# A change to a kernel

A Trainium2 kernel in raw Bass. Each change is traced through the code before it is run; then its result is given, and at the end why.

## The inputs

From the reference program:

~~~python
kernel_name = 'mk_seq_postln_d1_jaxref_r4_dfec09'
_drawn_inputs = setup_inputs
def setup_inputs(seed: int=0):
    np.random.seed(seed)
    _w = jnp.asarray
    def _L0_attn_setup():
        import jax, jax.numpy as jnp
        import numpy as np
        B, T, C = (4, 512, 256)
        NUM_HEADS = 16
        OUT_DIM = 256
        HEAD_DIM = OUT_DIM // NUM_HEADS
        key = jax.random.key(seed)
        kx, kk, kq, kv, kp = jax.random.split(key, 5)
        return {'x': jax.random.normal(kx, (B, T, C), dtype=jnp.float32), 'W_key': jax.random.normal(kk, (OUT_DIM, C), dtype=jnp.float32), 'W_query': jax.random.normal(kq, (OUT_DIM, C), dtype=jnp.float32), 'W_value': jax.random.normal(kv, (OUT_DIM, C), dtype=jnp.float32), 'W_proj': jax.random.normal(kp, (OUT_DIM, OUT_DIM), dtype=jnp.float32)}
    _L0_attn_in = _L0_attn_setup()
    def _L0_ffn_setup():
        import jax, jax.numpy as jnp
        import numpy as np
        DIM = 256
        NUM_EXPERTS = 8
        HIDDEN = 1024
        CAP_FACTOR = 2.0
        B, S = (4, 512)
        key = jax.random.key(seed)
        ks = jax.random.split(key, 6)
        scale_r = 1.0 / np.sqrt(DIM)
        scale_1 = 1.0 / np.sqrt(DIM)
        scale_2 = 1.0 / np.sqrt(HIDDEN)
        return {'x': jax.random.normal(ks[0], (B, S, DIM), dtype=jnp.float32), 'router_w': jax.random.uniform(ks[1], (NUM_EXPERTS, DIM), jnp.float32, -scale_r, scale_r), 'w1': jax.random.uniform(ks[2], (NUM_EXPERTS, DIM, HIDDEN), jnp.float32, -scale_1, scale_1), 'b1': jax.random.uniform(ks[3], (NUM_EXPERTS, HIDDEN), jnp.float32, -scale_1, scale_1), 'w2': jax.random.uniform(ks[4], (NUM_EXPERTS, HIDDEN, DIM), jnp.float32, -scale_2, scale_2), 'b2': jax.random.uniform(ks[5], (NUM_EXPERTS, DIM), jnp.float32, -scale_2, scale_2)}
    _L0_ffn_in = _L0_ffn_setup()
    _d = {'L0_attn_x': _L0_attn_in['x'], 'L0_attn_W_key': _L0_attn_in['W_key'], 'L0_attn_W_query': _L0_attn_in['W_query'], 'L0_attn_W_value': _L0_attn_in['W_value'], 'L0_attn_W_proj': _L0_attn_in['W_proj'], 'L0_ffn_router_w': _L0_ffn_in['router_w'], 'L0_ffn_w1': _L0_ffn_in['w1'], 'L0_ffn_b1': _L0_ffn_in['b1'], 'L0_ffn_w2': _L0_ffn_in['w2'], 'L0_ffn_b2': _L0_ffn_in['b2']}
    _x0 = _d['L0_attn_x']
    _d['L0_attn_x'] = jax.random.normal(jax.random.fold_in(jax.random.key(seed), 1), (8, 512, 256), dtype=_x0.dtype)
    del _x0
    return _d
def setup_inputs(seed=0):
    import zlib
    import numpy as np
    out = dict(_drawn_inputs(seed))
    spreads = {}
    factors = {'L0_ffn_b1': 8.0, 'L0_ffn_b2': 8.0}
    for name, (base, spread) in spreads.items():
        noise = np.random.default_rng([zlib.crc32(name.encode()), seed]).standard_normal(out[name].shape)
        drawn = base * np.exp(spread * noise) if base else spread * noise
        out[name] = jnp.asarray(drawn.astype(out[name].dtype))
    for name, factor in factors.items():
        out[name] = (out[name] * factor).astype(out[name].dtype)
    return out
~~~

## The kernel

This version passes the check below. Parts that the changes do not touch are left out, as marked.

~~~python
import numpy as np
import concourse.bass as bass
from concourse import mybir
from contextlib import ExitStack
F32 = mybir.dt.float32
F32R = mybir.dt.float32r
BF16 = mybir.dt.bfloat16
I32 = mybir.dt.int32
U32 = mybir.dt.uint32
ALU = mybir.AluOpType
ACT = mybir.ActivationFunctionType
AX = mybir.AxisListType
P = 128
B, T, C = 8, 512, 256
H, D = 16, 16
E, HID = 8, 1024
CAP = int(T * 2.0 / E) + 1
KC = C // P
TT = T // P
KH = HID // P
PAIRS = H // 2
GROUPS = H // 4
VW = 32
BIG_NEG = -1.0e30
EPS = 1e-5
S_SCALE = float(C) ** -1 * float(D) ** -0.5
O_SCALE = float(C) ** -0.5 * float(C) ** -0.5
K_PARTS = (0, 0, 1, 1, 0, 2)
Q_PARTS = (0, 1, 0, 1, 2, 0)
BLOCKS = len(K_PARTS) + len(Q_PARTS)
KQ = len(K_PARTS) * D
KM = KQ + 3
ST_UNITS = (((0, 0, 0),), ((0, 1, 0), (0, 3, 384)), ((0, 2, 0), (1, 2, 256)), ((1, 0, 0),), ((1, 1, 0), (1, 3, 384)))
UP = len(ST_UNITS)
ST_AT = {(h, kb): (u, c) for u, unit in enumerate(ST_UNITS) for h, kb, c in unit}
N_UNITS = [(qb, h - heads + 1, heads) for h in range(H) for qb, heads in ((3, 1), (2, 1), (1, 2), (0, 4)) if (h + 1) % heads == 0]
NU = len(N_UNITS)
N_QUARTER = NU // 4
ST_RING, N_RING, PT_RING = 2, 3, 4
STAGES = (
# ... lines 41 to 75 left out
NAT_LEAD = 3
HH = H // 2
HALF = T // 2
B_AT = 64
EARLY = 6
ROUNDS = -(-CAP // 8)
PIECES = 4
CUT_AT = [(B - 1, 12 + 3 * piece) for piece in range(2 * PIECES)]
NEXT_CUT_AT, NEXT_LOW_AT = ((B, 1), (B, 12)), (B, 11)
PICK_AT = ((B - 2, 33), (B - 2, 35), (B, 3))
ROUND_AT = [(B - 1, place) for place in (11, 12, 14, 15, 17, 18, 20, 21, 23, 24, 26, 27, 29, 31, 33, 35, 37)]
STARTED = [(-2, stage, n) for stage in ("qk", "v", "stack") for n in range(4)]
STARTED += [(-1, "stack", 0), (-1, "nmcut", 0), (-1, "nm", 0)]
AV_PLACES = (4, 5, 6, 7)
BY_ACT = ("qk", "v", "nm", "ot")
BY_DVE = ("onorm", "proj", "pick", "picked")
# ... lines 92 to 136 left out
def numbers(stages):
    return {x: n for n, x in enumerate(x for x in steps() if x[0] in stages)}
def pick_round(nc, link, pool, best, at, r):
    src, eight = pool[r % 2], slice(8 * r, 8 * r + 8)
    link(nc.vector.max(best[:, eight], src[:, :]))
    link(nc.vector.max_index(at[:, eight], best[:, eight], src[:, :]))
    if r + 1 < ROUNDS:
        link(nc.vector.match_replace(pool[(r + 1) % 2][:, :], best[:, eight], src[:, :], -1.0))
def take_halves(nc, halves, scores, seqs):
    n = (seqs.stop - seqs.start) * E
    for half in range(2):
        yield nc.vector.tensor_copy(halves[:, :, half * B_AT:half * B_AT + n],
                                    scores[:, 2 * half:2 * half + 2, seqs, :].rearrange("p t b e -> p t (b e)"))
def put_halves(nc, ps, halves, n, ident):
    for t in range(2):
        ins = nc.tensor.transpose(ps[0:B_AT + n, t * P:(t + 1) * P], halves[:, t, 0:B_AT + n], ident[:, :])
    return ins
def turn_halves(nc, ps, best_f, best, n, ident):
    rows = B_AT + n
    for row, first, last, at in ((P, 0, 1, 0), (1, P, 0, 4 * n + B_AT)):
        for x, begin, col in ((best_f, first, 0), (best, first, n), (best, last, 3 * n), (best_f, last, 2 * n)):
            ins = nc.tensor.transpose(ps[0:row, at + col:at + col + rows], x[:, begin:begin + row], ident[0:rows, 0:rows])
    return ins
def piece_of(part, name, piece):
    if name == "w1":
        return part[:, piece * KC // PIECES, (piece % 2) * HID // 2:(piece % 2 + 1) * HID // 2]
    return part[:, piece * KH // PIECES:(piece + 1) * KH // PIECES, :]
def weight_parts(ahead, name, slot):
    m, n = (KC, HID) if name == "w1" else (KH, C)
    both = ahead[name][:, slot, :].bitcast(F32R).rearrange("p (i m n) -> p i m n", i=2, m=m)
    return both[:, 0, :, :], both[:, 1, :, :]
def attention(nc, block, both, ctx, xt_d, x_d, wqkv_d, wp_d, wpn_d, rw_d, x1_d, acc_d, ident, mirror, halves, scores, chosen, w1_d, w2_d, b1_d, ahead):
    def sb(name, shape, dt):
        return ctx.enter_context(nc.sbuf_tensor(name, shape, dt))
    def pb(name, shape, dt=F32):
        return ctx.enter_context(nc.psum_tensor(name, shape, dt))
    def sem(name):
        return both.enter_context(nc.semaphore(name))
# ... lines 175 to 205 left out
    half = sb("half", [P, TT], F32)
# ... lines 207 to 279 left out
    part_d = nc.dram_tensor("part_d", [2, 2, 3, 2, P, T], BF16).ap()
# ... lines 281 to 283 left out
    def is_first(stage, b):
        return stage in ("qk", "v") and b == 0
    def stage_bank(stage, b, n):
        return st_ps[act_no[(stage, b, n)] % ST_RING] if is_first(stage, b) else stage_ps[turn_no[(stage, b, n)] % 2]
    seen = {"x1_out": x1_out, "scored": scored, "left_in": left_in, "dve_free": dve_free, "dve_last": len(dve_no)}
    @block.sync
    def _(sp):
        def store_rows(b):
            sp.wait_ge(x1_ready, TT * (b + 1))
            for dst in (x1_d, acc_d):
                sp.dma_start(dst[b * T:(b + 1) * T, :].rearrange("(t p) n -> p t n", p=P), res[:, b % 2, :, :]).then_inc(x1_out, 16)
        seen["store_rows"] = store_rows
        def load_xt(b):
            sp.dma_start(xt[:, :, :], xt_d[:, b * T:(b + 1) * T].rearrange("(k p) n -> p k n", p=P)).then_inc(xt_in, 16)
        sp.dma_start(pt[:, 0, 0:3, :], wqkv_d.rearrange("(k p) n -> p k n", p=P)).then_inc(w_in, 16)
        load_xt(0)
        sp.dma_start(rw[:, :, :], rw_d.rearrange("(k p) n -> p k n", p=P)).then_inc(rw_in, 16)
        for stage, b, n in steps():
            if stage == "split" and b + 1 < B:
                sp.wait_ge(x_split, b + 1)
                load_xt(b + 1)
                if b == 0:
                    sp.dma_start(wpn[:, :, :], wpn_d.rearrange("(k p) n -> p k n", p=P)).then_inc(wpn_in, 16)
                    sp.dma_start(wp[:, :, 0:C], wp_d.rearrange("(k p) n -> p k n", p=P)).then_inc(wp_in, 16)
            elif stage == "res":
                if b >= 2:
                    sp.wait_ge(x1_out, 32 * (b - 1))
                sp.dma_start(res[:, b % 2, :, :], x_d[b * T:(b + 1) * T, :].rearrange("(t p) n -> p t n", p=P)).then_inc(res_in[b % 2], 16)
            elif stage == "qk":
                tile, which, half_ = 4 * b + n, n % 2, n // 2
                sp.wait_ge(qk_first, tile + 1)
                sp.wait_ge(qk_rest, tile + 1)
                if b >= 2:
                    sp.wait_ge(stack_in[half_][b % 2], 16 * BLOCKS * (b // 2))
                for part in range(3):
                    sp.dma_start(part_d[which, b % 2, part, half_, :, :], parts[:, tile % 2, part, :]).then_inc(parts_out[tile % 2], 16)
            elif stage == "stack":
                for parity in range(2):
                    sp.wait_ge(parts_out[parity], 48 * (2 * b + n + 1))
                if b >= 2:
                    sp.wait_ge(st_done, ((b - 2) * PAIRS + 4 * (n + 1)) * UP)
                for which, stack, blocks in ((0, qst, Q_PARTS), (1, kst, K_PARTS)):
                    for at, part in enumerate(blocks):
                        src = part_d[which, b % 2, part, n, :, :].rearrange("(h d) n -> d h n", d=D)
                        sp.dma_start(stack[at:KQ:len(blocks), b % 2, HH * n:HH * (n + 1), :], src).then_inc(stack_in[n][b % 2], 16)
                if (b, n) == (B - 1, 1):
                    sp.wait_ge(x_split, B)
                    sp.wait_ge(qk_rest, 4 * B)
                    sp.dma_start(ahead["b1"][:, :, :], b1_d.rearrange("p (e m) -> p e m", e=E)).then_inc(ahead["b1_in"], 16)
                    sp.dma_start(ahead["w1_raw"][:, :, :], w1_d[0].rearrange("(k p) n -> p k n", p=P)).then_inc(ahead["w1_in"], 16)
                    sp.dma_start(ahead["w2_raw"][:, :, :], w2_d[0].rearrange("(k p) n -> p k n", p=P)).then_inc(ahead["w2_in"], 16)
            elif stage == "picked":
                sp.wait_ge(left_out, 2)
                sp.dma_start(chosen["left_f"][0:EARLY, :], end_no[:, :]).then_inc(left_in, 16)
                sp.dma_start(chosen["left_gate"][0:EARLY, :], end_gate[:, :]).then_inc(left_in, 16)
            elif stage == "load":
                sp.wait_ge(ahead["w1_cut"], PIECES)
                sp.dma_start(ahead["w1_raw"][:, :, :], w1_d[1].rearrange("(k p) n -> p k n", p=P)).then_inc(ahead["w1_in"], 16)
                sp.wait_ge(ahead["w2_cut"], PIECES)
                sp.dma_start(ahead["w2_raw"][:, :, :], w2_d[1].rearrange("(k p) n -> p k n", p=P)).then_inc(ahead["w2_in"], 16)
            elif stage == "x1" and n == TT - 1 and b < B - 1:
                store_rows(b)
        sp.wait_ge(left_in, 32)
        sp.wait_ge(dve_ready, dve_no[("proj", B - 1, TT - 1)] + 1)
# ... lines 348 to 350 left out
        def link(ins):
            made[0] += 1
            ins.then_inc(pool_step, 1)
            pool.wait_ge(pool_step, made[0])
        link(nc.gpsimd.memset(ident[:, :], 0.0))
        link(nc.gpsimd.affine_select(out=ident[:, :], in_=ident[:, :], compare_op=ALU.not_equal, fill=1.0, base=0,
                                     pattern=[[-1, P]], channel_multiplier=1))
# ... lines 358 to 369 left out
        for stage, b, n in steps():
# ... lines 371 to 421 left out
        def finish_row(b, n):
            act.wait_ge(rstd_ready, b + 1)
            row = res[:, b % 2, n, :]
            nc.scalar.activation(row, row, ACT.Identity, bias=shift[:, n:n + 1], scale=rstd[:, n:n + 1]).then_inc(x1_ready, 1)
        def exponentials(b):
            act.wait_ge(lg_ready, b + 1)
            if b >= 1:
                act.wait_ge(scored, b)
            nc.scalar.activation(lge[:, :, :], lg[:, :, :], ACT.Exp).then_inc(lexp, 1)
        seen.update(finish_row=finish_row, exponentials=exponentials)
        for stage, b, n in steps():
# ... lines 433 to 496 left out
    def _(dve):
        made = [0]
        def link(ins):
            made[0] += 1
            ins.then_inc(dve_step, 1)
            dve.wait_ge(dve_step, made[0])
# ... lines 503 to 506 left out
        def logits(b):
            u = scores[:, :, b, :]
            dve.wait_ge(dve_free, dve_no[("proj", b, TT - 1)] + 1)
            link(nc.vector.tensor_reduce(out=lmax[:, :], in_=u, axis=AX.X, op=ALU.max))
            if b >= 1:
                dve.wait_ge(lexp, b)
            link(nc.vector.tensor_tensor(lg[:, :, :], u, lmax[:, :].unsqueeze(2).to_broadcast([P, TT, E]), ALU.subtract))
            dve.wait_ge(rstd_ready, b + 1)
            nc.vector.tensor_tensor(lg[:, :, :], lg[:, :, :], rstd[:, :].unsqueeze(2).to_broadcast([P, TT, E]), ALU.mult).then_inc(lg_ready, 1)
        def shares(b):
            dve.wait_ge(lexp, b + 1)
            link(nc.vector.tensor_reduce(out=lsum[:, :], in_=lge[:, :, :], axis=AX.X, op=ALU.add))
            link(nc.vector.reciprocal(linv[:, :], lsum[:, :]))
            nc.vector.tensor_tensor(scores[:, :, b, :], lge[:, :, :], linv[:, :].unsqueeze(2).to_broadcast([P, TT, E]), ALU.mult).then_inc(scored, 1)
        seen.update(logits=logits, shares=shares)
        for stage, b, n in steps():
# ... lines 523 to 616 left out
            elif stage == "joined":
# ... lines 618 to 629 left out
                nc.vector.tensor_tensor(chosen["tok_no"][:, 0:EARLY, :], no[:, :].rearrange("p (b e) -> p b e", b=EARLY),
                                        base_i[:, :].unsqueeze(2).to_broadcast([P, EARLY, E]), ALU.add).then_inc(dve_free, 1)
                a_no, a_by, b_no, b_by = (ends[:, at:at + early] for at in (0, early, 2 * early + B_AT, 3 * early + B_AT))
                nc.vector.tensor_tensor(end_side[:, :], a_by, b_by, ALU.is_ge).then_inc(dve_step, 1)
                nc.vector.tensor_tensor(end_gate[:, :], a_by, b_by, ALU.max).then_inc(left_out, 1)
                nc.vector.scalar_tensor_tensor(end_no[:, :], a_no, -float(HALF), b_no, ALU.add, ALU.subtract).then_inc(dve_step, 1)
                made[0] += 2
                dve.wait_ge(dve_step, made[0])
                link(nc.vector.tensor_tensor(end_no[:, :], end_no[:, :], end_side[:, :], ALU.mult))
                nc.vector.scalar_tensor_tensor(end_no[:, :], end_no[:, :], float(HALF), b_no, ALU.add, ALU.add).then_inc(left_out, 1)
            elif stage == "score" and b < B - 1:
                shares(b)
    @block.tensor
    def _(pe):
        pe.wait_ge(w_split, 1)
        for stage, b, n in steps():
# ... lines 646 to 759 left out
            elif stage == "pick":
                pe.wait_ge(scored, EARLY)
                pe.wait_ge(halved, 2)
                put_halves(nc, ps, halves, early, ident).then_inc(dve_ready, 1)
            elif stage == "picked":
                pe.wait_ge(best_ready, 1)
                turn_halves(nc, ps, best_f, best, early, ident).then_inc(dve_ready, 1)
            elif stage == "joined":
                pe.wait_ge(sides_in, 2)
                pe.wait_ge(bases, 3)
                nc.tensor.matmul(stage_bank("picked", b, n)[:, 0:2 * early], mirror[:, :], sides[:, 2 * early + B_AT:],
                                 start=True, stop=True).then_inc(mirrored, 1)
    return seen
LEFT = B
CHUNKS = ((0, 1, 2), (3, 4, 5), (6, 7, LEFT))
NC = len(CHUNKS)
LATE = B - EARLY
JOBS = [(0, 0), (0, 1), (1, 0), (1, 1), (0, 2), (1, 2)] + [(e, c) for e in range(2, E - 1) for c in range(NC)]
JOBS += [(E - 1, c) for c in (2, 0, 1)]
NQ = len(JOBS)
H_RING, Y_RING, TOK_RING, G_RING = 3, 2, 3, 3
TURN_AT, FETCH_AT = 6, 5
LO_BY_POOL = 2
PICKED_AT, JOINED_AT = (2, 1), (2, 2)
ROWS_AT, LAST_ROWS_AT = (-1, 3), (-1, 3)
ROUNDS_IN = (3, 8, 6)
DOWN_AT = (2, 5, 8)
def reach(tile):
    return EARLY * T if tile < EARLY else B * T
def rows_of(tile):
    return B if tile == LEFT else P
def job(q):
    e, c = JOBS[q]
    return e, CHUNKS[c], sum(rows_of(j) for j in CHUNKS[c])
FIRST_JOB = {e: min(q for q in range(NQ) if JOBS[q][0] == e) for e in range(E)}
LAST_JOB = {e: max(q for q in range(NQ) if JOBS[q][0] == e) for e in range(E)}
FINISH = [((NQ - 2, 0), "load", 6), ((NQ - 2, 1), "load", 7), ((NQ - 2, 4), "norm", 6), ((NQ - 2, 7), "norm", 7),
          ((NQ - 1, 0), "load", 0), ((NQ - 1, 1), "load", 1), ((NQ - 1, 3), "load", 2), ((NQ - 1, 4), "norm", 0),
          ((NQ - 1, 5), "load", 3), ((NQ - 1, 8), "load", 4), ((NQ - 1, 9), "load", 5)]
FINISH += [((NQ - 1, 9), "norm", b) for b in range(1, 6)]
FIN_NO = {b: n for n, b in enumerate(b for _, stage, b in FINISH if stage == "load")}
FIN_OWN = 4
def low_at(stage, e, piece):
    if e == 1:
        return -1, 4 + piece
    q, m = cut_at("cut1" if stage == "low1" else "cut2", e)
    m += (2 if stage == "low1" else 3) + piece
    return q + m // (KH + 2), m % (KH + 2)
def cut_at(stage, e):
    if stage == "cut1":
        return FIRST_JOB[e] - 2, 1
    return max(FIRST_JOB[e] - 2, LAST_JOB[e - 2] + 1 if e >= 2 else 0), 4
def expert_steps():
# ... lines 813 to 815 left out
    for q in range(-1, NQ):
        for m in range(KH + 2):
# ... lines 818 to 835 left out
            if (q, m) == JOINED_AT:
                yield "joined", 0, 0
            if m == (1 if q < 0 else TURN_AT + 2 if q + 2 == LAST_JOB[0] else TURN_AT) and q + 2 < NQ:
                yield "turn", q + 2, 0
            if m == FETCH_AT and TOK_RING <= q + 3 < NQ:
                yield "fetch", q + 3, 0
            if q >= 0 and m in DOWN_AT:
                yield "down", q, m // 3
            for e in range(1, E):
                for stage in ("low1", "low2") if e > 1 else ("low2",):
                    for piece in range(PIECES):
                        if (q, m) == low_at(stage, e, piece):
                            yield stage, e, piece
def adds_before():
    out = {}
    for q, (e, c) in enumerate(JOBS):
        for j in CHUNKS[c]:
            out[q, j] = {}
            for x in range(B + 1) if j == LEFT else (j, LEFT):
                adders = [JOBS[qq][0] for qq in range(q) if x in CHUNKS[JOBS[qq][1]]]
                out[q, j][x] = max([n + 1 for n, adder in enumerate(adders) if adder != e], default=0)
    return out
ADDS = adds_before()
def experts(nc, block, both, ctx, seen, x1_d, acc_d, w1_d, w2_d, b2_d, out_d, ident, mirror, halves, scores, chosen, ahead):
    def sb(name, shape, dt):
        return ctx.enter_context(nc.sbuf_tensor(name, shape, dt))
    def sem(name):
        return both.enter_context(nc.semaphore(name))
    late = LATE * E
    tok_no, gate, left_f, left_gate = (chosen[n] for n in ("tok_no", "gate", "left_f", "left_gate"))
# ... lines 866 to 885 left out
    tok = [ahead["tok0"], ahead["tok1"]] + [sb(f"tok{n}", [P, 3, C], F32) for n in range(2, TOK_RING)]
# ... lines 887 to 892 left out
    fin_own = sb("fin", [P, FIN_OWN, TT, C], F32)
    fin = [fin_own[:, n, :, :] for n in range(FIN_OWN)]
    for raw in (w1_raw[:, :, :].rearrange("p k n -> p (k n)"), w2_raw[:, :, :].rearrange("p m n -> p (m n)")):
        fin += [raw[:, n * TT * C:(n + 1) * TT * C].rearrange("p (t n) -> p t n", t=TT) for n in range(2)]
    stats2 = sb("stats2", [P, TT, 6], F32)
    mv2 = sb("mv2", [P, B, TT, 2], F32)
    ve2 = sb("ve2", [P, B, TT], F32)
    nmean = sb("nmean", [P, B, TT], F32)
    half2 = sb("half2", [P, TT], F32)
    rstd2 = sb("rstd2", [P, B, TT], F32)
    shift2 = sb("shift2", [P, B, TT], F32)
    tp_ps = [ctx.enter_context(nc.psum_tensor(f"tp_ps{n}", [P, T], F32)) for n in range(KC)]
    h_ps = [ctx.enter_context(nc.psum_tensor(f"h_ps{n}", [P, T], F32)) for n in range(H_RING)]
    y_ps = [ctx.enter_context(nc.psum_tensor(f"y_ps{n}", [P, T], F32)) for n in range(Y_RING)]
    pick_ps = ctx.enter_context(nc.psum_tensor("pick_ps", [P, T], F32))
    rows_ready = sem("rows_ready")
    rows_taken = sem("rows_taken")
    dve_step2 = sem("dve_step2")
    bases = sem("bases2")
    best_ready = sem("best_ready2")
    best_t = sem("best_t")
    left_in = sem("left_in2")
# ... lines 915 to 918 left out
    picked = sem("picked")
# ... lines 920 to 924 left out
    tp_done = sem("tp_done")
    tp_hi = sem("tp_hi")
    tp_lo = sem("tp_lo")
    h_done = sem("h_done")
    g_done = sem("g_done")
    g_hi, g_lo = sem("g_hi"), sem("g_lo")
    y_done = sem("y_done")
    y_out = sem("y_out")
    y_ready = sem("y_ready")
    added = [sem(f"added{n}") for n in range(B + 1)]
    fin_in = [sem(f"fin_in{n}") for n in range(B)]
    fin_step = sem("fin_step")
    fin_var, fin_rstd, fin_done = sem("fin_var"), sem("fin_rstd"), sem("fin_done")
    fin_out = sem("fin_out")
    @block.sync
    def _(sp):
        def load_w1(e):
            sp.wait_ge(w1_cut, PIECES * e)
            sp.dma_start(w1_raw[:, :, :], w1_d[e].rearrange("(k p) n -> p k n", p=P)).then_inc(w1_in, 16)
        def load_w2(e):
            sp.wait_ge(w2_cut, PIECES * e)
            sp.dma_start(w2_raw[:, :, :], w2_d[e].rearrange("(k p) n -> p k n", p=P)).then_inc(w2_in, 16)
        sp.dma_start(b2[:, :, :], b2_d.rearrange("e c -> (e c)").rearrange("(o n) -> o n", o=1).to_broadcast([P, E * C])).then_inc(b2_in, 16)
        load_w1(2)
        for stage, q, n in expert_steps():
            if stage == "lastrows":
                seen["store_rows"](B - 1)
            elif stage == "low1" and n == PIECES - 1 and q + 1 < E:
                load_w1(q + 1)
            elif stage == "low2" and n == PIECES - 1 and q + 1 < E:
                load_w2(q + 1)
            elif stage == "load":
                at = FIN_NO[q]
                sp.wait_ge(added[q], 16 * E)
                sp.wait_ge(added[LEFT], 16 * E)
                if at >= FIN_OWN:
                    sp.wait_ge(w1_cut, PIECES * E)
                    sp.wait_ge(w2_cut, PIECES * E)
                sp.dma_start(fin[at], acc_d[q * T:(q + 1) * T, :].rearrange("(t p) n -> p t n", p=P)).then_inc(fin_in[at], 16)
            elif stage == "joined":
                sp.wait_ge(left_out, 2)
                sp.dma_start(left_f[EARLY:B, :], end_no[:, :]).then_inc(left_in, 16)
                sp.dma_start(left_gate[EARLY:B, :], end_gate[:, :]).then_inc(left_in, 16)
        sp.wait_ge(fin_out, 16 * B)
    @block.gpsimd
    def _(pool):
        def choice(e, j):
            return left_no[:, e:e + 1] if j == LEFT else tok_no[:, j, e:e + 1]
        def gather(q):
            e, tiles, _ = job(q)
            if q >= TOK_RING:
                pool.wait_ge(tp_done, KC * (q - TOK_RING + 1))
            if LEFT in tiles:
                pool.wait_ge(picked, 2)
                pool.wait_ge(seen["x1_out"], 32 * B)
            for at, j in enumerate(tiles):
                nc.gpsimd.indirect_dma_start(tok[q % TOK_RING][0:rows_of(j), at, :], None, x1_d[0:reach(j), :],
                                             bass.IndirectOffsetOnAxis(ap=choice(e, j), axis=0)).then_inc(tok_in[q % TOK_RING], 16)
        nc.gpsimd.iota(base_i[:, :, :], pattern=[[T, LATE], [0, E]], base=EARLY * T + HALF, channel_multiplier=0).then_inc(bases, 1)
        nc.gpsimd.iota(lbase_i[:, :], pattern=[[0, E]], base=0, channel_multiplier=T).then_inc(bases, 1)
        nc.gpsimd.memset(half2[:, :], -0.5).then_inc(bases, 1)
        pool.wait_ge(seen["dve_free"], seen["dve_last"])
        gather(2)
        for stage, q, n in expert_steps():
            if stage == "fetch":
                gather(q)
            elif stage == "up" and q < LO_BY_POOL:
                _, _, cols = job(q)
                at = KH * q + n
                if q >= 2 and n == 0:
                    pool.wait_ge(y_done, 3 * (q - 1))
                pool.wait_ge(g_hi, at + 1)
                nc.gpsimd.tensor_tensor(h_lo[:, q % 2, n, 0:cols], g[:, at % G_RING, 0:cols],
                                        h_hi[:, q % 2, n, 0:cols].bitcast(F32), ALU.subtract).then_inc(g_lo, 1)
            elif stage == "down":
                e, tiles, _ = job(q)
                j = tiles[n]
                pool.wait_ge(y_ready, 3 * q + n + 1)
                for other, count in ADDS[q, j].items():
                    if count:
                        pool.wait_ge(added[other], 16 * count)
                nc.gpsimd.indirect_dma_start(acc_d[0:reach(j), :], bass.IndirectOffsetOnAxis(ap=choice(e, j), axis=0),
                                             y[0:rows_of(j), j, :], None, compute_op=ALU.add).then_inc(added[j], 16)
            elif stage == "norm":
                at = FIN_NO[q]
                pool.wait_ge(bases, 3)
                pool.wait_ge(fin_var, 2 * (at + 1))
                nc.gpsimd.tensor_tensor(rstd2[:, at, :], ve2[:, at, :], half2[:, :], ALU.pow).then_inc(fin_rstd, 1)
                pool.wait_ge(fin_rstd, 2 * at + 1)
                nc.gpsimd.tensor_tensor(shift2[:, at, :], nmean[:, at, :], rstd2[:, at, :], ALU.mult).then_inc(fin_rstd, 1)
    @block.scalar
    def _(act):
        for stage, q, n in expert_steps():
            if stage == "turn":
                _, _, cols = job(q)
                for k in range(KC):
                    act.wait_ge(tp_done, KC * q + k + 1)
                    if q >= TOK_RING:
                        act.wait_ge(h_done, KH * (q - TOK_RING + 1))
                    nc.scalar.activation(tt_hi[:, q % TOK_RING, k, 0:cols], tp_ps[k][:, 0:cols], ACT.Copy).then_inc(tp_hi, 1)
            elif stage == "up":
                e, _, cols = job(q)
                at = KH * q + n
                if at == 0:
                    act.wait_ge(ahead["b1_in"], 16)
                act.wait_ge(h_done, at + 1)
                if at >= G_RING:
                    act.wait_ge(g_lo, at - G_RING + 1)
                nc.scalar.activation(g[:, at % G_RING, 0:cols], h_ps[at % H_RING][:, 0:cols], ACT.Gelu,
                                     bias=b1[:, e, n:n + 1]).then_inc(g_done, 1)
                if q >= 2 and n == 0:
                    act.wait_ge(y_done, 3 * (q - 1))
                act.wait_ge(g_done, at + 1)
                nc.scalar.activation(h_hi[:, q % 2, n, 0:cols], g[:, at % G_RING, 0:cols], ACT.Copy).then_inc(g_hi, 1)
            elif stage in ("cut1", "cut2"):
                raw, hi, came, done = (w1_raw, w1_hi, w1_in, w1_top) if stage == "cut1" else (w2_raw, w2_hi, w2_in, w2_top)
                if q >= 2 and stage == "cut1":
                    act.wait_ge(h_done, KH * (LAST_JOB[q - 2] + 1))
                elif q >= 2:
                    act.wait_ge(y_done, 3 * (LAST_JOB[q - 2] + 1))
                act.wait_ge(came, 16 * (q + 1))
                nc.scalar.activation(hi[q % 2], raw[:, :, :], ACT.Copy).then_inc(done, PIECES)
            elif stage == "lastlog":
                seen["exponentials"](B - 1)
            elif stage == "lastrows":
                for t in range(TT):
                    seen["finish_row"](B - 1, t)
        def store(b, at):
            act.wait_ge(fin_done, TT * (at + 1))
            act.dma_start(out_d[b * T:(b + 1) * T, :].rearrange("(t p) n -> p t n", p=P), fin[at]).then_inc(fin_out, 16)
        for b, at in FIN_NO.items():
            act.wait_ge(fin_rstd, 2 * (at + 1))
            for t in range(TT):
                row = fin[at][:, t, :]
                nc.scalar.activation(row, row, ACT.Identity, bias=shift2[:, at, t:t + 1], scale=rstd2[:, at, t:t + 1]).then_inc(fin_done, 1)
            if at:
                store(last, at - 1)
            last = b
        store(last, B - 1)
    @block.vector
    def _(dve):
        made = [0]
        def link(ins):
            made[0] += 1
            ins.then_inc(dve_step2, 1)
            dve.wait_ge(dve_step2, made[0])
        for stage, q, n in expert_steps():
            if stage == "turn":
                _, _, cols = job(q)
                for k in range(KC):
                    dve.wait_ge(tp_hi, KC * q + k + 1)
                    nc.vector.tensor_tensor(tt_lo[:, q % TOK_RING, k, 0:cols], tp_ps[k][:, 0:cols],
                                            tt_hi[:, q % TOK_RING, k, 0:cols].bitcast(F32), ALU.subtract).then_inc(tp_lo, 1)
            elif stage == "lastlog":
                seen["logits"](B - 1)
# ... lines 1080 to 1083 left out
            elif stage == "round":
                if n == 0:
                    dve.wait_ge(rows_ready, 1)
                    nc.vector.tensor_copy(row_pool[0][:, :], pick_ps[0:both_halves, 0:HALF]).then_inc(rows_taken, 1)
                    dve.wait_ge(rows_taken, 1)
                pick_round(nc, link, row_pool, best, best_at, n)
                if n == ROUNDS - 1:
                    nc.vector.tensor_copy(best_f[:, :], best_at[:, :]).then_inc(best_ready, 1)
            elif stage == "picked":
                dve.wait_ge(best_t, 1)
                nc.vector.tensor_copy(sides[:, :], pick_ps[:, 0:4 * late + B_AT]).then_inc(sides_in, 1)
                nc.vector.tensor_copy(ends[:, :], pick_ps[0:1, 4 * late + B_AT:8 * late + 2 * B_AT]).then_inc(sides_in, 1)
            elif stage == "joined":
                second = [pick_ps[:, at * late:(at + 1) * late] for at in range(2)]
# ... lines 1098 to 1102 left out
                link(nc.vector.tensor_tensor(end_no[:, :], end_no[:, :], end_side[:, :], ALU.mult))
                nc.vector.scalar_tensor_tensor(end_no[:, :], end_no[:, :], float(HALF), b_no, ALU.add, ALU.add).then_inc(left_out, 1)
                dve.wait_ge(mirrored, 1)
                link(nc.vector.tensor_tensor(first_side[:, :], sides[:, late:2 * late], second[1], ALU.is_ge))
# ... lines 1107 to 1109 left out
                link(nc.vector.tensor_tensor(no[:, :], no[:, :], second[0], ALU.add))
                nc.vector.tensor_tensor(tok_no[:, EARLY:B, :], no[:, :].rearrange("p (b e) -> p b e", b=LATE), base_i[:, :, :], ALU.add).then_inc(picked, 1)
                dve.wait_ge(left_in, 32)
                dve.wait_ge(seen["left_in"], 32)
                nc.vector.tensor_tensor(left_no[:, :], left_f[:, :], lbase_i[:, :], ALU.add).then_inc(picked, 1)
            elif stage in ("low1", "low2"):
                name, raw, hi, lo, top, done = (("w1", w1_raw, w1_hi, w1_lo, w1_top, w1_cut) if stage == "low1" else
# ... lines 1117 to 1120 left out
            elif stage == "up" and q >= LO_BY_POOL:
# ... lines 1122 to 1125 left out
                if q == LO_BY_POOL and n == 0:
                    dve.wait_ge(g_lo, at)
                dve.wait_ge(g_hi, at + 1)
                nc.vector.tensor_tensor(h_lo[:, q % 2, n, 0:cols], g[:, at % G_RING, 0:cols],
                                        h_hi[:, q % 2, n, 0:cols].bitcast(F32), ALU.subtract).then_inc(g_lo, 1)
            elif stage == "down":
                e, tiles, _ = job(q)
                j, at = tiles[n], 3 * q + n
                rows, before = rows_of(j), sum(j in CHUNKS[c] for _, c in JOBS[:q])
                dve.wait_ge(y_done, at + 1)
                if at == 0:
                    dve.wait_ge(b2_in, 16)
                if before:
                    dve.wait_ge(added[j], 16 * before)
                nc.vector.tensor_tensor(y[0:rows, j, :], y_ps[at % Y_RING][0:rows, 0:C], b2[0:rows, e, :], ALU.add).then_inc(y_out, 1)
                dve.wait_ge(y_out, at + 1)
                by = left_gate[:, e:e + 1] if j == LEFT else gate[:, j, e:e + 1]
                nc.vector.tensor_scalar(y[0:rows, j, :], y[0:rows, j, :], by, None, ALU.mult).then_inc(y_ready, 1)
            elif stage == "norm":
                at = FIN_NO[q]
                dve.wait_ge(fin_in[at], 16)
                for t in range(TT):
                    nc.vector.bn_stats(stats2[:, t, :], fin[at][:, t, :]).then_inc(fin_step, 1)
                dve.wait_ge(fin_step, 2 * TT * at + TT)
                for t in range(TT):
                    nc.vector.bn_aggr(mv2[:, at, t, :], stats2[:, t, :]).then_inc(fin_step, 1)
                dve.wait_ge(fin_step, 2 * TT * (at + 1))
                nc.vector.tensor_scalar_add(ve2[:, at, :], mv2[:, at, :, 1], EPS).then_inc(fin_var, 1)
                nc.vector.tensor_scalar_mul(nmean[:, at, :], mv2[:, at, :, 0], -1.0).then_inc(fin_var, 1)
    @block.tensor
    def _(pe):
        for stage, q, n in expert_steps():
            e, tiles, cols = job(q) if stage in ("turn", "up", "down") else (0, (), 0)
            if stage == "turn":
                pe.wait_ge(tok_in[q % TOK_RING], 48 * (q // TOK_RING + 1))
                for k in range(KC):
                    if q:
                        pe.wait_ge(tp_lo, KC * (q - 1) + k + 1)
                    for at, j in enumerate(tiles):
                        rows = rows_of(j)
                        ins = nc.tensor.transpose(tp_ps[k][:, at * P:at * P + rows], tok[q % TOK_RING][0:rows, at, k * P:(k + 1) * P],
                                                  ident[0:rows, 0:rows])
                    ins.then_inc(tp_done, 1)
            elif stage == "rows":
                pe.wait_ge(seen["dve_free"], seen["dve_last"])
                pe.wait_ge(seen["scored"], B)
                pe.wait_ge(halved, 2)
                put_halves(nc, pick_ps, halves, late, ident).then_inc(rows_ready, 1)
            elif stage == "picked":
                pe.wait_ge(best_ready, 1)
                turn_halves(nc, pick_ps, best_f, best, late, ident).then_inc(best_t, 1)
            elif stage == "joined":
                pe.wait_ge(sides_in, 2)
                nc.tensor.matmul(pick_ps[:, 0:2 * late], mirror[:, :], sides[:, 2 * late + B_AT:],
                                 start=True, stop=True).then_inc(mirrored, 1)
            elif stage == "up":
                at = KH * q + n
                if n == 0:
                    pe.wait_ge(tp_hi, KC * (q + 1))
                    pe.wait_ge(tp_lo, KC * (q + 1))
                    pe.wait_ge(w1_cut, PIECES * (e + 1))
                if at >= H_RING:
                    pe.wait_ge(g_done, at - H_RING + 1)
                units = slice(n * P, (n + 1) * P)
                terms = [(w, x, k) for w, x in ((w1_hi, tt_hi), (w1_hi, tt_lo), (w1_lo, tt_hi)) for k in range(KC)]
                for i, (w, x, k) in enumerate(terms):
                    ins = nc.tensor.matmul(h_ps[at % H_RING][:, 0:cols], w[e % 2][:, k, units], x[:, q % TOK_RING, k, 0:cols],
                                           start=i == 0, stop=i == len(terms) - 1)
                ins.then_inc(h_done, 1)
            elif stage == "down":
                at, rows = 3 * q + n, rows_of(tiles[n])
                if n == 0:
                    pe.wait_ge(g_hi, KH * (q + 1))
                    pe.wait_ge(g_lo, KH * (q + 1))
                    pe.wait_ge(w2_cut, PIECES * (e + 1))
                if at >= Y_RING:
                    pe.wait_ge(y_out, at - Y_RING + 1)
                toks = slice(n * P, n * P + rows)
                terms = [(x, w, m) for m in range(KH) for x, w in ((h_hi, w2_hi), (h_lo, w2_hi), (h_hi, w2_lo))]
                for i, (x, w, m) in enumerate(terms):
                    ins = nc.tensor.matmul(y_ps[at % Y_RING][0:rows, 0:C], x[:, q % 2, m, toks], w[e % 2][:, m, :],
                                           start=i == 0, stop=i == len(terms) - 1)
                ins.then_inc(y_done, 1)
def build(nc, xt_d, x_d, wqkv_d, wp_d, wpn_d, rw_d, w1_d, b1_d, w2_d, b2_d, out_d):
    x1_d = nc.dram_tensor("x1", [B * T, C], F32).ap()
    acc_d = nc.dram_tensor("acc", [B * T, C], F32).ap()
    with ExitStack() as both:
        def sb(name, shape, dt):
            return both.enter_context(nc.sbuf_tensor(name, shape, dt))
        ident = sb("ident", [P, P], F32)
        mirror = sb("mirror", [P, P], F32)
        halves = sb("halves", [P, 2, P], F32)
        scores = sb("scores", [P, TT, B, E], F32)
        chosen = {
            "tok_no": sb("tok_no", [P, B, E], U32),
            "gate": sb("gate", [P, B, E], F32),
            "left_f": sb("left_f", [B, E], F32),
            "left_gate": sb("left_gate", [B, E], F32),
        }
        ahead = {
            "w1_raw": sb("w1_raw", [P, KC, HID], F32),
            "w2_raw": sb("w2_raw", [P, KH, C], F32),
            "tok0": sb("tok0", [P, 3, C], F32),
            "tok1": sb("tok1", [P, 3, C], F32),
            "w1": sb("w1_parts", [P, 2, 2 * KC * HID], F32),
            "w2": sb("w2_parts", [P, 2, 2 * KH * C], F32),
            "b1": sb("b1", [P, E, KH], F32),
            "b1_in": both.enter_context(nc.semaphore("b1_in")),
            "w1_top": both.enter_context(nc.semaphore("w1_top")),
            "w2_top": both.enter_context(nc.semaphore("w2_top")),
            "w1_cut": both.enter_context(nc.semaphore("w1_cut")),
            "w2_cut": both.enter_context(nc.semaphore("w2_cut")),
            "w1_in": both.enter_context(nc.semaphore("w1_in")),
            "w2_in": both.enter_context(nc.semaphore("w2_in")),
            "tok_in0": both.enter_context(nc.semaphore("tok_in0")),
            "tok_in1": both.enter_context(nc.semaphore("tok_in1")),
        }
        block = both.enter_context(nc.Block())
        with ExitStack() as ctx:
            seen = attention(nc, block, both, ctx, xt_d, x_d, wqkv_d, wp_d, wpn_d, rw_d, x1_d, acc_d, ident, mirror, halves, scores, chosen, w1_d, w2_d, b1_d, ahead)
        with ExitStack() as ctx:
            experts(nc, block, both, ctx, seen, x1_d, acc_d, w1_d, w2_d, b2_d, out_d, ident, mirror, halves, scores, chosen, ahead)
def kernel(L0_attn_x, L0_attn_W_key, L0_attn_W_query, L0_attn_W_value, L0_attn_W_proj,
# ... lines 1249 to 1267 left out
    args = [nc.dram_tensor(n, a.shape, mybir.dt.from_np(a.dtype), kind="ExternalInput").ap() for n, a in arrays.items()]
    out = nc.dram_tensor("out_0", (B * T, C), F32, kind="ExternalOutput").ap()
# ... lines 1270 to 1273 left out
~~~

## The check

Each version is built for the chip and then run in the instruction-level simulator with its race detector on. The run must end, and the outputs must be finite and agree with the reference within bounds. A version can fail by a data race, a semaphore race, a deadlock, NaN or inf, wrong values, a read of memory that it has not written, or a refusal by the build. The simulator fills memory that was never written with NaN and refuses most reads of bytes that still belong to an earlier tile.

## Change 1, to the kernel above

~~~diff
--- before.py
+++ after.py
@@ -784,6 +784,7 @@
 ROWS_AT, LAST_ROWS_AT = (-1, 3), (-1, 3)
 ROUNDS_IN = (3, 8, 6)
 DOWN_AT = (2, 5, 8)
+SHORT_DOWN_AT = (0, 1, 3)
 def reach(tile):
     return EARLY * T if tile < EARLY else B * T
 def rows_of(tile):
@@ -793,11 +794,16 @@
     return e, CHUNKS[c], sum(rows_of(j) for j in CHUNKS[c])
 FIRST_JOB = {e: min(q for q in range(NQ) if JOBS[q][0] == e) for e in range(E)}
 LAST_JOB = {e: max(q for q in range(NQ) if JOBS[q][0] == e) for e in range(E)}
-FINISH = [((NQ - 2, 0), "load", 6), ((NQ - 2, 1), "load", 7), ((NQ - 2, 4), "norm", 6), ((NQ - 2, 7), "norm", 7),
-          ((NQ - 1, 0), "load", 0), ((NQ - 1, 1), "load", 1), ((NQ - 1, 3), "load", 2), ((NQ - 1, 4), "norm", 0),
-          ((NQ - 1, 5), "load", 3), ((NQ - 1, 8), "load", 4), ((NQ - 1, 9), "load", 5)]
-FINISH += [((NQ - 1, 9), "norm", b) for b in range(1, 6)]
-FIN_NO = {b: n for n, b in enumerate(b for _, stage, b in FINISH if stage == "load")}
+ON_CHIP = CHUNKS[JOBS[NQ - 1][1]]
+FINISH = [((NQ - 2, 0), "load", 6), ((NQ - 2, 1), "load", 7)] + [((NQ - 2, 2), "load", b) for b in ON_CHIP]
+FINISH += [((NQ - 2, 4), "norm", 6), ((NQ - 2, 7), "norm", 7)]
+FINISH += [((NQ - 2, 8), "load", b) for b in (0, 1, 2)]
+FINISH += [((NQ - 1, 0), "norm", 0), ((NQ - 1, 4), "norm", 1)]
+ON_CHIP_AT = [((NQ - 2, 0), "spot", b) for b in ON_CHIP]
+ON_CHIP_AT += [((NQ - 1, 7), "spread", ON_CHIP[0]), ((NQ - 1, 8), "spread", ON_CHIP[1]), ((NQ - 1, 8), "spread", ON_CHIP[2])]
+ON_CHIP_AT += [((NQ - 1, 8), "norm", b) for b in (2,) + ON_CHIP]
+NORMS = [b for _, stage, b in FINISH + ON_CHIP_AT if stage == "norm"]
+FIN_NO = {b: n for n, b in enumerate(NORMS)}
 FIN_OWN = 4
 def low_at(stage, e, piece):
     if e == 1:
@@ -839,8 +845,12 @@
                 yield "turn", q + 2, 0
             if m == FETCH_AT and TOK_RING <= q + 3 < NQ:
                 yield "fetch", q + 3, 0
-            if q >= 0 and m in DOWN_AT:
-                yield "down", q, m // 3
+            down_at = SHORT_DOWN_AT if q == NQ - 2 else DOWN_AT
+            if q >= 0 and m in down_at:
+                yield "down", q, down_at.index(m)
+            for at, stage, b in ON_CHIP_AT:
+                if (q, m) == at:
+                    yield stage, b, 0
             for e in range(1, E):
                 for stage in ("low1", "low2") if e > 1 else ("low2",):
                     for piece in range(PIECES):
@@ -901,10 +911,14 @@
     half2 = sb("half2", [P, TT], F32)
     rstd2 = sb("rstd2", [P, B, TT], F32)
     shift2 = sb("shift2", [P, B, TT], F32)
+    place = sb("place", [P, T], F32)
+    spot_no = sb("spot_no", [P, len(ON_CHIP)], F32)
+    spots = [buf[:, :, :].rearrange("p a c -> p (a c)")[:, 0:T] for buf in tok]
     tp_ps = [ctx.enter_context(nc.psum_tensor(f"tp_ps{n}", [P, T], F32)) for n in range(KC)]
     h_ps = [ctx.enter_context(nc.psum_tensor(f"h_ps{n}", [P, T], F32)) for n in range(H_RING)]
     y_ps = [ctx.enter_context(nc.psum_tensor(f"y_ps{n}", [P, T], F32)) for n in range(Y_RING)]
     pick_ps = ctx.enter_context(nc.psum_tensor("pick_ps", [P, T], F32))
+    spread_ps = [tp_ps, [pick_ps, h_ps[0]], [h_ps[1], h_ps[2]]]
     rows_ready = sem("rows_ready")
     rows_taken = sem("rows_taken")
     dve_step2 = sem("dve_step2")
@@ -936,6 +950,8 @@
     fin_step = sem("fin_step")
     fin_var, fin_rstd, fin_done = sem("fin_var"), sem("fin_rstd"), sem("fin_done")
     fin_out = sem("fin_out")
+    placed, spotted = sem("placed"), sem("spotted")
+    spread_done, spread_in = sem("spread_done"), sem("spread_in")
     @block.sync
     def _(sp):
         def load_w1(e):
@@ -955,7 +971,7 @@
                 load_w2(q + 1)
             elif stage == "load":
                 at = FIN_NO[q]
-                sp.wait_ge(added[q], 16 * E)
+                sp.wait_ge(added[q], 16 * (E - 1 if q in ON_CHIP else E))
                 sp.wait_ge(added[LEFT], 16 * E)
                 if at >= FIN_OWN:
                     sp.wait_ge(w1_cut, PIECES * E)
@@ -965,7 +981,12 @@
                 sp.wait_ge(left_out, 2)
                 sp.dma_start(left_f[EARLY:B, :], end_no[:, :]).then_inc(left_in, 16)
                 sp.dma_start(left_gate[EARLY:B, :], end_gate[:, :]).then_inc(left_in, 16)
-        sp.wait_ge(fin_out, 16 * B)
+        for half in range(2):
+            rows = slice(half * TT // 2, (half + 1) * TT // 2)
+            sp.wait_ge(fin_done, TT * (B - 1) + (half + 1) * TT // 2)
+            sp.dma_start(out_d[NORMS[-1] * T:(NORMS[-1] + 1) * T, :].rearrange("(t p) n -> p t n", p=P)[:, rows, :],
+                         fin[B - 1][:, rows, :]).then_inc(fin_out, 16)
+        sp.wait_ge(fin_out, 16 * (B + 1))
     @block.gpsimd
     def _(pool):
         def choice(e, j):
@@ -996,7 +1017,9 @@
                 pool.wait_ge(g_hi, at + 1)
                 nc.gpsimd.tensor_tensor(h_lo[:, q % 2, n, 0:cols], g[:, at % G_RING, 0:cols],
                                         h_hi[:, q % 2, n, 0:cols].bitcast(F32), ALU.subtract).then_inc(g_lo, 1)
-            elif stage == "down":
+            elif stage == "spot" and q == ON_CHIP[0]:
+                nc.gpsimd.iota(place[:, :].bitcast(I32), pattern=[[1, T]], base=0, channel_multiplier=0).then_inc(placed, 1)
+            elif stage == "down" and q < NQ - 1:
                 e, tiles, _ = job(q)
                 j = tiles[n]
                 pool.wait_ge(y_ready, 3 * q + n + 1)
@@ -1056,11 +1079,10 @@
             act.wait_ge(fin_rstd, 2 * (at + 1))
             for t in range(TT):
                 row = fin[at][:, t, :]
-                nc.scalar.activation(row, row, ACT.Identity, bias=shift2[:, at, t:t + 1], scale=rstd2[:, at, t:t + 1]).then_inc(fin_done, 1)
+                total = spread_ps[-1][t // 2][:, t % 2 * C:(t % 2 + 1) * C] if b == ON_CHIP[-1] else row
+                nc.scalar.activation(row, total, ACT.Identity, bias=shift2[:, at, t:t + 1], scale=rstd2[:, at, t:t + 1]).then_inc(fin_done, 1)
             if at:
-                store(last, at - 1)
-            last = b
-        store(last, B - 1)
+                store(NORMS[at - 1], at - 1)
     @block.vector
     def _(dve):
         made = [0]
@@ -1138,14 +1160,37 @@
                 if before:
                     dve.wait_ge(added[j], 16 * before)
                 nc.vector.tensor_tensor(y[0:rows, j, :], y_ps[at % Y_RING][0:rows, 0:C], b2[0:rows, e, :], ALU.add).then_inc(y_out, 1)
+                if q == NQ - 1:
+                    continue
                 dve.wait_ge(y_out, at + 1)
                 by = left_gate[:, e:e + 1] if j == LEFT else gate[:, j, e:e + 1]
                 nc.vector.tensor_scalar(y[0:rows, j, :], y[0:rows, j, :], by, None, ALU.mult).then_inc(y_ready, 1)
+            elif stage == "spot":
+                n, e = ON_CHIP.index(q), JOBS[NQ - 1][0]
+                dve.wait_ge(tp_done, KC * NQ)
+                if n == 0:
+                    dve.wait_ge(placed, 1)
+                    link(nc.vector.tensor_copy(place[:, :], place[:, :].bitcast(I32)))
+                link(nc.vector.tensor_scalar_add(spot_no[:, n:n + 1], tok_no[:, q, e:e + 1], -float(q * T)))
+                nc.vector.tensor_scalar(spots[n], place[:, :], spot_no[:, n:n + 1], gate[:, q, e:e + 1], ALU.is_equal, ALU.mult).then_inc(spotted, 1)
+            elif stage == "spread" and q != ON_CHIP[-1]:
+                n, at = ON_CHIP.index(q), FIN_NO[q]
+                dve.wait_ge(fin_in[at], 16)
+                for half in range(2):
+                    rows = fin[at][:, 2 * half:2 * half + 2, :].rearrange("p t n -> p (t n)")
+                    dve.wait_ge(spread_done, TT * n + 2 * half + 2)
+                    nc.vector.tensor_tensor(rows, spread_ps[n][half][:, :], rows, ALU.add).then_inc(spread_in, 1)
             elif stage == "norm":
                 at = FIN_NO[q]
                 dve.wait_ge(fin_in[at], 16)
+                if q in ON_CHIP[:-1]:
+                    dve.wait_ge(spread_in, 2 * (ON_CHIP.index(q) + 1))
                 for t in range(TT):
-                    nc.vector.bn_stats(stats2[:, t, :], fin[at][:, t, :]).then_inc(fin_step, 1)
+                    rows = fin[at][:, t, :]
+                    if q == ON_CHIP[-1]:
+                        dve.wait_ge(spread_done, TT * (len(ON_CHIP) - 1) + t // 2 * 2 + 2)
+                        rows = spread_ps[-1][t // 2][:, t % 2 * C:(t % 2 + 1) * C]
+                    nc.vector.bn_stats(stats2[:, t, :], rows).then_inc(fin_step, 1)
                 dve.wait_ge(fin_step, 2 * TT * at + TT)
                 for t in range(TT):
                     nc.vector.bn_aggr(mv2[:, at, t, :], stats2[:, t, :]).then_inc(fin_step, 1)
@@ -1195,17 +1240,38 @@
             elif stage == "down":
                 at, rows = 3 * q + n, rows_of(tiles[n])
                 if n == 0:
-                    pe.wait_ge(g_hi, KH * (q + 1))
-                    pe.wait_ge(g_lo, KH * (q + 1))
                     pe.wait_ge(w2_cut, PIECES * (e + 1))
+                    if q < NQ - 2:
+                        pe.wait_ge(g_hi, KH * (q + 1))
+                        pe.wait_ge(g_lo, KH * (q + 1))
                 if at >= Y_RING:
                     pe.wait_ge(y_out, at - Y_RING + 1)
                 toks = slice(n * P, n * P + rows)
                 terms = [(x, w, m) for m in range(KH) for x, w in ((h_hi, w2_hi), (h_lo, w2_hi), (h_hi, w2_lo))]
                 for i, (x, w, m) in enumerate(terms):
+                    if n == 0 and q >= NQ - 2 and i % 3 == 0:
+                        pe.wait_ge(g_hi, KH * q + m + 1)
+                        pe.wait_ge(g_lo, KH * q + m + 1)
                     ins = nc.tensor.matmul(y_ps[at % Y_RING][0:rows, 0:C], x[:, q % 2, m, toks], w[e % 2][:, m, :],
                                            start=i == 0, stop=i == len(terms) - 1)
                 ins.then_inc(y_done, 1)
+            elif stage == "spread":
+                n = ON_CHIP.index(q)
+                if n == 0:
+                    pe.wait_ge(tp_lo, KC * NQ)
+                    pe.wait_ge(g_done, KH * NQ)
+                    pe.wait_ge(picked, 2)
+                pe.wait_ge(spotted, n + 1)
+                summed = q == ON_CHIP[-1]
+                if summed:
+                    pe.wait_ge(fin_in[FIN_NO[q]], 16)
+                for t in range(TT):
+                    bank = spread_ps[n][t // 2][:, t % 2 * C:(t % 2 + 1) * C]
+                    if summed:
+                        nc.tensor.matmul(bank, ident[:, :], fin[FIN_NO[q]][:, t, :], start=True, stop=False)
+                    if t == 0:
+                        pe.wait_ge(y_out, 3 * (NQ - 1) + n + 1)
+                    nc.tensor.matmul(bank, spots[n][:, t * P:(t + 1) * P], y[:, q, :], start=not summed, stop=True).then_inc(spread_done, 1)
 def build(nc, xt_d, x_d, wqkv_d, wp_d, wpn_d, rw_d, w1_d, b1_d, w2_d, b2_d, out_d):
     x1_d = nc.dram_tensor("x1", [B * T, C], F32).ap()
     acc_d = nc.dram_tensor("acc", [B * T, C], F32).ap()
~~~

### Trace

1. The diff, in order.
 - Schedule constants: `SHORT_DOWN_AT`, `ON_CHIP`, a new `FINISH`, `ON_CHIP_AT`, `NORMS`, and `FIN_NO` numbered by norms.
 - `expert_steps`: other slots for "down", new stages "spot" and "spread", late "norm".
 - Buffers: `place` (2 KiB a partition), `spot_no`, and views `spots` over `tok` and `spread_ps` over `tp_ps`, `pick_ps`, `h_ps`.
 - Semaphores `placed`, `spotted`, `spread_done`, `spread_in`.
 - sync: the load threshold and two half stores at the end.
 - gpsimd: an iota, and no scatter for the last job.
 - scalar: the last batch is read from PSUM, with new store numbering.
 - vector: spot, spread, norm changes, and no gate multiply for the last job.
 - tensor: finer waits in down, plus the spread matmuls.

2. Numbers. `JOBS` has 6 + 15 + 3 = 24 entries: job 21 is (7,2), 22 is (7,0), 23 is (7,1). `ON_CHIP` = (3,4,5). `NORMS` = 6,7,0,1,2,3,4,5, so `FIN_NO` gives batch 3 number 5, batch 4 number 6, batch 5 number 7, batch 2 number 4. Norm steps arrive as (22,4), (22,7), (23,0), (23,4), then four at (23,8), in `FIN_NO` order. The cumulative `fin_step` and `fin_rstd` counts therefore agree. The lines of `expert_steps` that yield "up" and the `FINISH` entries are left out. The visible turn of q+2 at q, and down q waiting for all of h, imply up q+1 at (q,m).

3. Loads. Batches 3, 4, 5 wait `added[q]` >= 112. Seven jobs hold each before job 23, and job 23 no longer scatters, so 112 is the final value, not a partial one. `added[LEFT]` >= 128 covers the leftover rows. Buffers 4..7 lie over w1_raw and w2_raw, and both cuts must reach 32 first; the cuts for expert 7 fall in steps 19 to 20. Could scatters of job 22 collide with these loads? Tiles 0..2 hold row numbers of their own batches, so the bytes differ. The earlier load of batch 0 beside scatters of job 23 was the same kind of disjointness. Batches 0..2 wait 128, which job 22's scatters supply.

4. Short down. PE at (22,0) issues down 22 n=0, waiting `g_hi`, `g_lo` >= 176+m+1 before each m. These come from the ups of job 22, all issued in step 21. At n=1, `y_out` >= 66; at n=2, `y_out` >= 67, which DVE gives in its down n=0. Job 23's first h write (slot 1) waits `y_done` >= 66, i.e. job 21 finished reading slot 1. Job 22 uses slot 0. The later n reuse h values already waited for. For job 23 the counts run 185..192. No cycle appears whichever of up and down comes first inside a slot.

5. Spot. DVE waits `tp_done` >= 48, the last transposes of job 23, issued at (21,6). Those required every `tok_in`, so no gather is writing tok and no transpose is reading it: the overwrite by `spots` is ordered. The view is 512 of 768 elements. `placed` comes from pool at (22,0) after its down 22 n=0, which waits `y_ready` >= 67. DVE produces that in its own down n=0, yielded before "spot" in the same slot. No deadlock. The iota writes int32, then `tensor_copy` converts in place under `link`. `spot_no` goes through `link` before it is a pointer scalar, which matters because the Trainium skill's VectorE page says an unwaited same-engine scalar is read stale. Both pointer scalars, `spot_no` and `gate`, are F32, so they have the same dtype, as that page requires.

6. Is `tok_no` for batches 3..5 visible to DVE? It was written with an increment of `dve_free`. Pool waited for that, gathered, PE waited `tok_in`, and DVE waited `tp_done`. The chain is complete. The values are absolute rows under 4096, so subtracting q*512 gives 0..511 exactly.

7. Spread arithmetic. lhsT is slots x tokens, holding gate where the token matches, and rhs is y without gate but with b2. The output row p of block t is token t*128+p, the layout of fin. The 128 slots of a batch name distinct tokens, and the 129th goes through LEFT. The value equals the removed gate multiply and scatter-add. The dtype of y is declared in a left-out line; spots, ident and fin are F32.

8. Banks. Batch 3 uses tp_ps; PE waits `tp_lo` >= 48, and each `tp_lo` followed `tp_hi`, so both readers are done. Batch 4 uses pick_ps and h_ps[0], and batch 5 uses h_ps[1], h_ps[2]. `g_done` >= 192 closes all Gelu reads and `picked` >= 2 closes the selection reads. y_ps is separate. In one bank, t=0 covers columns 0:256 and t=1 covers 256:512, each with start=True. Does the second start spoil the first? The PSUM page says it clears bits, not data, and the first group is already complete, including for batch 5, where ident then spots finishes before the next start. No accumulation is left open.

9. Reader against writer in a bank. DVE for batch 3 waits `spread_done` >= 2 then 4; for batch 4, 6 then 8. bn_stats for batch 5 waits 10 for t=0,1 and 12 for t=2,3. Each value means the matmuls of both blocks of that bank have landed, since matmuls complete in order, and PE then does not write that bank again. ACT reads h_ps[1] and h_ps[2] after `fin_rstd` >= 16, which follows all bn_stats, so DVE and ACT do not meet there. ACT then overwrites fin[7], whose PE reads ended before `spread_done` 12.

10. y hazards. For job 23, DVE writes y[:, 3..5] after `added` >= 112, so the old scatters have read it. PE waits `y_out` >= 70, 71, 72 before the product. DVE's (23,7) spread needs only 70 and fin_in[5], while PE issues spread 3 before down n=2. PE's down n=2 needs `y_out` >= 70, already due. DVE's down n=2 comes before spread 4, so 72 arrives and batch 5 proceeds. No circle. The skipped `y_ready` increments had one consumer, pool's down, now guarded by `q < NQ - 1`.

11. In-place add for batches 3 and 4: one input PSUM, one SBUF. The norm waits `spread_in` >= 2 then 4. Batch 5 is never added in fin; instead PE adds fin[7] through ident after fin_in[7], and both stats and the final activation read the total.

12. Stores. ACT stores numbers 0..6, seven times 16. SP stores number 7 in two halves after `fin_done` >= 30 and 32, two times 16. Total 144 = 16*(B+1), the final wait. Each batch goes out once.

13. Space. PSUM stays 2+3+2+1 = 8 banks. SBUF grows about 2 KiB; several allocations are left out, so no total can be formed. Four more semaphores; the full count is likewise not visible.

14. Weighing. The riskiest new access is the matmul into h_ps and pick_ps, closed by `pe.wait_ge(g_done, KH * NQ)` and `pe.wait_ge(picked, 2)`. Next is the overwrite of tok, closed by `dve.wait_ge(tp_done, KC * NQ)`. What remains is unseen: SBUF room, the dtype of y and the hidden yields. The forecast is a pass.

Verdict before the run: it passes the check (chance of passing: 85 in 100).

### Result

The version passed the check. It also gave the right result on a Trainium2 chip.

## Why change 1 passed

A near version failed with a data race:

~~~text
PsumBankConflict: PSUM bank conflict (core 0): DVE READ(h_ps1) and the earlier PE WRITE(h_ps1) both use PSUM bank 3, partitions 0-31, and nothing orders them: the earlier instruction is PE instruction #5304 and engine DVE is only synchronized with PE instructions through #5302.
Prior Instruction I-14802 :  PE Matmult out=[dt.float32@h_ps1_set+256:[[512, 128], [1, 256]]] in=[dt.float32@y_set+1280:[[2304, 128], [1, 256]], dt.float32@tok2_set+128:[[768, 128], [1, 128]]] start_tensor_calc=False stop_tensor_calc=True tile_size=(128, 128) tile_position=(0, 0)  update:S[spread_done]++1
[cut]
~~~

From that version to this one:

~~~diff
--- before.py
+++ after.py
@@ -1189,5 +1189,5 @@
                     rows = fin[at][:, t, :]
                     if q == ON_CHIP[-1]:
-                        dve.wait_ge(spread_done, TT * (len(ON_CHIP) - 1) + t + 1)
+                        dve.wait_ge(spread_done, TT * (len(ON_CHIP) - 1) + t // 2 * 2 + 2)
                         rows = spread_ps[-1][t // 2][:, t % 2 * C:(t % 2 + 1) * C]
                     nc.vector.bn_stats(stats2[:, t, :], rows).then_inc(fin_step, 1)
~~~

The easiest place to break was the last batch, whose totals stay in PSUM. `spread_ps[-1]` is `[h_ps[1], h_ps[2]]`. Each bank holds two row blocks, `t % 2 * C`, so columns 0:256 and 256:512 share one bank.

The kept line waits for `TT * (len(ON_CHIP) - 1) + t // 2 * 2 + 2`: 10 for t = 0 and 1, 12 for t = 2 and 3. `bn_stats` therefore starts only when both blocks of its bank are finished, and PE then does not write that bank again.

The near version waited `+ t + 1`, which is 9 for t = 0. That covers the first block only. Its message names a DVE read of `h_ps1` against PE instruction #5304, a write at `h_ps1_set+256` from `tok2_set+128` (the t = 1 block), with DVE synchronized only through #5302. The columns differ but the bank is the same.

The deciding rule is on the PSUM page and in the message: accesses of two engines are ordered by bank and quadrant, not by address. The page measured the collision on trn2; the near version on a chip is not run.

Elsewhere, `g_done` 192, `tp_lo` 48 and `picked` 2 free the reused banks, `tp_done` 48 frees the tok buffers, and `fin_rstd` 16 keeps ACT behind the statistics.

The trace in hindsight. The forecast was right. Step 9 decided it: it worked out the waits 10 and 12 and tied them to both blocks of a bank, exactly where the near version fails.

Step 10 is false in "needs only 70 and fin_in[5]". DVE also waits `spread_done` 2 and 4, and before those PE waits `spotted` 1, `tp_lo` 48, `g_done` 192 and `picked` 2. All of them are supplied, so the conclusion stands.

Steps 2 and 4 inferred the place of "up" from left-out lines; step 7 left the dtype of y open; step 13 could form no SBUF total or semaphore count. The pass settles that the build accepts these and the run ends.

To carry over. When a change makes a second engine read PSUM that TensorE fills in several blocks, check that each read is ordered against every write into the same bank and quadrant, whichever of the two comes first, not just against the writes into the columns it reads.
